# A change to a kernel

A Trainium2 kernel in raw Bass. Each change is traced through the code before it is run; then its result is given, and at the end why.

## The kernel

This version passes the check below. Parts that the changes do not touch are left out, as marked.

~~~python
from contextlib import ExitStack
import concourse.bass as bass
from concourse import mybir
ALU = mybir.AluOpType
ACT = mybir.ActivationFunctionType
AX_X = mybir.AxisListType.X
F32 = mybir.dt.float32
BF16 = mybir.dt.bfloat16
I32 = mybir.dt.int32
P = 128
EPS = 1e-5
TOP_K = 2
def xattn_moe_kernel(nc, x, ctx_in, wq, bq, wo, bo, gate_wt, gate_b, w1, b1, w3, b3, w2, b2,
                     sw1, sb1, sw3, sb3, sw2, sb2, out):
    B, S, D = x.shape
    T = B * S
    NT = T // P
    TB = S // P
    DK = 16
    H = D // DK
    GH = 4
    NG = H // GH
    KC = D // P
    E, _, F = w1.shape
    FC = -(-F // P)
    FL = F - (FC - 1) * P
    MAX_BLOCKS = (T * TOP_K + E * (P - 1)) // P
    assert S == 512 and D == 256 and H == 16 and FL % 32 == 0 and FL < P
    SCALE = float(DK) ** -0.5
# ... lines 30 to 37 stand in the diff
        def sb(name, shape, dt=F32):
            return stack.enter_context(nc.sbuf_tensor(name, shape, dt))
        def sem(name):
            return stack.enter_context(nc.semaphore(name))
        xres = sb("xres", [P, NT, D])
        xn = sb("xn", [P, NT, D])
# ... lines 44 to 47 left out
        ident = sb("ident", [P, P])
        ident_b = sb("ident_b", [P, P], BF16)
        stats = sb("stats", [P, TB, 6])
        mv = sb("mv", [P, TB, 2])
        var = sb("var", [P, TB])
        lnv = sb("lnv", [P, TB])
        y0 = sb("y0", [P, TB])
        newt = sb("newt", [P, TB])
        rstd = sb("rstd", [P, TB])
# ... lines 57 to 65 left out
        sb13_sb = sb("sb13_sb", [P, FC, 2])
        gw_sb = sb("gw_sb", [P, KC, E])
        gb_sb = sb("gb_sb", [P, E])
        W13_N, W2_N, B13_N = E * KC * 2 * F, E * FC * D, E * 2 * F
        QK_N, V_N, PR_N, VG_N = NG * GH * S // 2, NT * D, 8 * S, 2 * TB * GH * 32
        arena = sb("arena", [P, max(W13_N + W2_N + B13_N, 2 * QK_N + V_N + PR_N + VG_N)])
# ... lines 72 to 78 stand in the diff
        v_grp = arena[:, o:o + VG_N].rearrange("p (r j h d) -> p r j h d", r=2, j=TB, h=GH)
        w13_sb = arena[:, 0:W13_N].rearrange("p (e k f) -> p e k f", e=E, k=KC)
        w2_sb = arena[:, W13_N:W13_N + W2_N].rearrange("p (e c d) -> p e c d", e=E, c=FC)
        b13_sb = arena[:, W13_N + W2_N:W13_N + W2_N + B13_N].rearrange("p (e f) -> p e f", e=E)
        PB = [("cst", 2 * TB * D), ("xT", KC * S), ("cT", KC * S), ("kf", KC * S), ("qf", KC * S),
              ("qparts", 3 * KC * S // 2), ("kparts", 3 * KC * S // 2)]
        FB = [("x2T", KC * T), ("lgT", S), ("sa", 2 * S), ("sz", 2 * S), ("shT", FC * S)]
# ... lines 86 to 89 left out
        def carve(parts):
            at, got = 0, {}
# ... lines 92 to 103 left out
        x2T = fb["x2T"].rearrange("p (k t) -> p k t", k=KC)
        lgT = fb["lgT"]
        sh_a = fb["sa"].rearrange("p (r s) -> p r s", r=2)
        sh_z = fb["sz"].rearrange("p (r s) -> p r s", r=2)
        sh_hT = fb["shT"].rearrange("p (c s) -> p c s", c=FC)
# ... lines 109 to 143 left out
        ps = stack.enter_context(nc.psum_tensor("ps", [P, 8, 512], F32))
# ... lines 145 to 151 left out
        s_ew = sem("s_ew")
        s_x = [sem(f"s_x{b}") for b in range(B)]
        s_c = [sem(f"s_c{r}") for r in range(2)]
# ... lines 155 to 160 stand in the diff
        s_cTp = sem("s_cTp")
        s_xTp = sem("s_xTp")
        s_cT = sem("s_cT")
# ... lines 164 to 172 left out
        s_kd = sem("s_kd")
        s_qd = sem("s_qd")
        s_st = [sem(f"s_st{g}") for g in range(NG)]
        s_mrow = [sem(f"s_mrow{g}") for g in range(NG)]
        s_ones = sem("s_ones")
        s_rp = sem("s_rp")
        s_rc = sem("s_rc")
# ... lines 180 to 182 left out
        s_exp = sem("s_exp")
        s_pv = sem("s_pv")
        s_pvc = sem("s_pvc")
        s_vg = sem("s_vg")
        s_norm = sem("s_norm")
        s_gTp = sem("s_gTp")
        s_gT = sem("s_gT")
        s_gp = sem("s_gp")
        s_ge = sem("s_ge")
        s_glp = sem("s_glp")
        s_gl = sem("s_gl")
# ... lines 194 to 200 left out
        s_a1 = sem("s_a1")
        s_z1 = sem("s_z1")
        s_h1 = sem("s_h1")
        s_dn1 = sem("s_dn1")
        s_y1 = sem("s_y1")
# ... lines 206 to 220 left out
        def loop(eng, lo, hi, body):
            with eng.Fori(lo, hi) as i:
                body(i)
        def pairs(eng, n, body):
# ... lines 225 to 230 stand in the diff
        def ring_base(b):
            return PRE + PER + (PER + TB) * (b - 1) if not isinstance(b, int) or b else PRE
        def step_units(g, with_wo, with_s1, with_m):
            units = []
            for t in range(TB):
                if t == 1 and with_m:
                    units.append(("m", 0))
                if with_s1:
# ... lines 239 to 245 left out
        def batch_units(b):
            at, offs = 0, []
# ... lines 248 to 251 left out
        def bank_of(b, k):
            return (ring_base(b if isinstance(b, int) and b == 0 else 1) + k) % 3
        RING_END = ring_base(B - 1) + batch_units(B - 1)[1]
        block = stack.enter_context(nc.Block())
        @block.sync
        def _(sp):
            sp.dma_start(wq_sb[:, :, :], wq.rearrange("(k p) e -> p k e", p=P)).then_inc(s_wq, 16)
            sp.dma_start(bq_sb[:, :], bq.rearrange("(k p) -> p k", p=P)).then_inc(s_bq, 16)
            sp.wait_ge(s_const, 3)
            def load(b, r, n):
# ... lines 262 to 269 stand in the diff
                if b < 2:
                    load(b, b, 0)
                sp.dma_start(xres[:, TB * b:TB * b + TB, :], x_v[b]).then_inc(s_x[b], 16)
            for g in range(NG):
                for j in range(GH):
                    h = GH * g + j
                    sp.dma_start(wo_sb[32 * j:32 * j + DK, g, :], wo[DK * h:DK * h + DK, :]).then_inc(s_wo, 16)
            sp.dma_start(wo_sb[DK:DK + 1, 0, :], bo.rearrange("(a d) -> a d", a=1)).then_inc(s_wo, 16)
# ... lines 278 to 280 left out
            sp.dma_start(sw2_sb[0:FL, FC - 1, :], sw2[(FC - 1) * P:F, :]).then_inc(s_sw, 16)
            sp.dma_start(sw2_sb[FL:FL + 1, FC - 1, :], sb2.rearrange("(a d) -> a d", a=1)).then_inc(s_sw, 16)
            for n, bias in enumerate((sb1, sb3)):
                sp.dma_start(sb13_sb[:, 0:FC - 1, n], bias[0:(FC - 1) * P].rearrange("(c p) -> p c", p=P)).then_inc(s_sw, 16)
                sp.dma_start(sb13_sb[0:FL, FC - 1, n:n + 1], bias[(FC - 1) * P:F].rearrange("(p a) -> p a", a=1)).then_inc(s_sw, 16)
            sp.dma_start(gw_sb[:, :, :], gate_wt.rearrange("(k p) e -> p k e", p=P)).then_inc(s_sw, 16)
            sp.dma_start(gb_sb[:, :], gate_b.rearrange("(a e) -> a e", a=1).to_broadcast([P, E])).then_inc(s_sw, 16)
            sp.dma_start(xs_dram.rearrange("(n p) d -> p n d", p=P),
                         zrow[:, :].rearrange("p (a d) -> p a d", a=1).to_broadcast([P, MAX_BLOCKS, D])).then_inc(s_zero, 16)
# ... lines 290 to 317 stand in the diff
                _, _, _ = kinds(b, 0)
                last = isinstance(b, int) and b == B - 1
                for g in range(NG):
# ... lines 321 to 330 left out
            sp.wait_ge(s_vg, NG * B)
# ... lines 332 to 335 left out
            sp.dma_start(w2_sb[0:FL, :, FC - 1, :], w2[:, (FC - 1) * P:F, :].rearrange("e p d -> p e d")).then_inc(s_ew, 16)
            sp.dma_start(w2_sb[FL:FL + 1, :, FC - 1, :], b2.rearrange("(a e) d -> a e d", a=1)).then_inc(s_ew, 16)
            for n, bias in enumerate((b1, b3)):
                sp.dma_start(b13_sb[:, :, n * F:n * F + F],
                             bias.rearrange("(a e) f -> a e f", a=1).to_broadcast([P, E, F])).then_inc(s_ew, 16)
            sp.wait_ge(s_scat, 16 * TOP_K * NT)
# ... lines 342 to 359 left out
            for j in range(NT):
                sp.wait_ge(s_fin, j + 1)
                sp.dma_start(out_v[j], xres[:, j, :]).then_inc(s_out, 16)
            sp.wait_ge(s_out, 16 * NT)
        @block.gpsimd
        def _(pool):
            chain = [0]
            def link(ins):
                chain[0] += 1
                ins.then_inc(s_pool, 1)
                pool.wait_ge(s_pool, chain[0])
# ... lines 371 to 382 left out
            pool.iota(iota_e[:, :], [[1, E]], base=-E, channel_multiplier=0,
                      allow_small_or_imprecise_dtypes=True).then_inc(s_const, 1)
            pool.iota(iota_n[:, :], [[1, MAX_BLOCKS]], base=0, channel_multiplier=0,
                      allow_small_or_imprecise_dtypes=True).then_inc(s_const, 1)
            pool.iota(iota_c[:, :], [[P, NT]], base=0, channel_multiplier=0,
                      allow_small_or_imprecise_dtypes=True).then_inc(s_const, 1)
            link(pool.memset(tB[:, :, :], 0.0))
            pool.memset(tB[:, :, DK:DK + 1], 1.0).then_inc(s_const, 1)
# ... lines 391 to 397 stand in the diff
                pool.wait_ge(s_vp, 2 * b + 4)
                pool.tensor_tensor(kf[:, :, :], kf[:, :, :], kparts[:, 0, :, :], ALU.subtract).then_inc(s_pool, 1)
                pool.wait_ge(s_pool, 6 + 3 * b)
# ... lines 401 to 404 left out
                split(b)
            def v_group(b, g):
                i = NG * b + g
# ... lines 408 to 414 stand in the diff
            pool.wait_ge(s_route, 1)
            pool.wait_ge(s_zero, 16)
            for j in range(NT):
                for k in range(TOP_K):
                    pool.indirect_dma_start(
                        out=xs_dram, out_offset=bass.IndirectOffsetOnAxis(ap=slot[:, k, j:j + 1], axis=0),
# ... lines 421 to 423 left out
            for j in range(NT):
                if j >= 4:
                    pool.wait_ge(s_fin, j - 3)
                for k in range(TOP_K):
                    pool.indirect_dma_start(
                        out=gath[:, j % 4, k, :], out_offset=None, in_=os_dram,
                        in_offset=bass.IndirectOffsetOnAxis(ap=slot[:, k, j:j + 1], axis=0)).then_inc(s_g[j % 4], 16)
        @block.scalar
        def _(act):
            for s, n in ((s_cT, 2), (s_xT, 2), (s_kf, 2), (s_qf, 2), (s_exp, 2), (s_gT, 2), (s_ge, 1),
                         (s_xbe, 1), (s_h, 2), (s_hT, 1)):
                act.sem_inc(s, n)
            act.wait_ge(s_bq, 16)
            act.activation(bqs_sb[:, :], bq_sb[:, :], ACT.Copy, scale=SCALE).then_inc(s_act, 1)
            def rstd_guess(n):
                act.wait_ge(s_var, n + 1)
# ... lines 440 to 446 stand in the diff
                    act.wait_ge(s_cTp, 2 * b + c + 1)
                    act.activation(cT[:, c, :], ps[:, 2 + c, :], ACT.Copy).then_inc(s_cT, 1)
                act.wait_ge(s_qp, 2 * b + 2)
                for c in range(KC):
                    act.wait_ge(s_xTp, 2 * b + c + 1)
                    act.activation(xT[:, c, :], ps[:, c, :], ACT.Copy).then_inc(s_xT, 1)
# ... lines 453 to 463 left out
            loop(act, 0, B, evac)
            def exps(i):
                for t in range(TB):
                    act.wait_ge(s_pv, TB * i + t + 1)
                    for q in range(2):
                        act.wait_ge(s_s2, 2 * TB * i + 2 * t + q + 1)
                        r = 4 * (t % 2) + 2 * q
# ... lines 471 to 485 stand in the diff
            def shared(b):
                def first(c):
                    n = FC * b + c
                    rows = P if c < FC - 1 else FL
                    act.wait_ge(s_up1, n + 1)
                    act.activation(sh_a[0:rows, c % 2, :], ps[0:rows, 2 * (c % 2), :], ACT.Identity,
                                   bias=sb13_sb[0:rows, c, 0:1]).then_inc(s_a1, 1)
                def silu(c):
                    n = FC * b + c
                    rows = P if c < FC - 1 else FL
                    act.wait_ge(s_z1, n + 1)
                    if c == 0:
                        act.wait_ge(s_dn1, 4 * b + 4)
                    act.activation(sh_hT[0:rows, c, :], sh_z[0:rows, c % 2, :], ACT.Silu).then_inc(s_h1, 1)
                first(0)
                first(1)
                silu(0)
                first(2)
                silu(1)
                silu(2)
            loop(act, 0, B, shared)
            def x_evac(n, par):
                act.wait_ge(s_xbp, n + 3)
                act.wait_ge(s_up, n + 1)
                act.activation(xbT[:, par, :, :], ps[:, 0, 0:D].rearrange("p (k s) -> p k s", k=KC),
                               ACT.Copy).then_inc(s_xbe, 1)
# ... lines 512 to 515 left out
            def h_evac(n, par):
# ... lines 517 to 520 left out
                act.activation(e_hT[0:FL, par, FC - 1, :], ps[0:FL, 5, (FC - 1) * P:FC * P], ACT.Copy).then_inc(s_hT, 1)
# ... lines 522 to 532 left out
                h_evac(n, n % 2)
        @block.vector
# ... lines 535 to 586 stand in the diff
                dve.wait_ge(s_dve, c0 + 2)
                dve.tensor_copy(qparts[:, 1, :, :], qf[:, :, :]).then_inc(s_dve, 1)
                dve.wait_ge(s_dve, c0 + 3)
                dve.tensor_tensor(qparts[:, 2, :, :], qf[:, :, :], qparts[:, 1, :, :], ALU.subtract).then_inc(s_qs, 1)
            loop(dve, 0, B, project)
            at[0] += 3 * B
            STEP = GH * TB + 1 + 3
            A0 = at[0]
            def scores_tile(n, bank, u, par):
                dve.wait_ge(s_rp, n + 1)
                dve.tensor_reduce(nmax[:, par, u:u + 1], ps[:, BR + bank, :], AX_X, ALU.max, negate=True).then_inc(s_rc, 1)
            def max_parts(n, par, last_unit, c0):
                dve.wait_ge(s_rc, 3 + last_unit + 1)
                dve.wait_ge(s_rp, last_unit + 1)
                dve.tensor_copy(mparts[:, 0, :], nmax[:, par, :]).then_inc(s_dve, 1)
                dve.wait_ge(s_dve, c0 + 1)
                dve.tensor_tensor(mparts[:, 1, :], nmax[:, par, :], mparts[:, 0, :], ALU.subtract).then_inc(s_mp, 1)
            def max_rows(n, bank, after):
                dve.wait_ge(s_rp, n + 1)
# ... lines 606 to 622 stand in the diff
            dve.wait_ge(s_const, 11)
            for n in range(2):
                for u in range(GH * TB):
                    k = n * (GH * TB + 1) + u
                    scores_tile(k, k % 3, u, n)
                if n == 0:
                    max_parts(0, 0, GH * TB - 1, A0)
                    m_unit = GH * TB
                    max_rows(m_unit, m_unit % 3, lambda: None)
                    dve.wait_ge(s_mT, 1)
                    dve.sem_inc(s_rc, 1)
            max_parts(1, 1, PRE - 1, A0 + 1)
            A1 = A0 + 2
            def steps(b):
                offs, total = batch_units(b)
                rb = ring_base(b)
                for g in range(NG):
                    i = NG * b + g
                    with_wo, with_s1, with_m = kinds(b, g)
# ... lines 642 to 666 stand in the diff
            steps(0)
            loop(dve, 1, B - 1, steps)
            steps(B - 1)
            normalise(NG * B - 1, NG - 1, A1 + 3 * (NG * B) - 4)
            for j in range(TB):
# ... lines 672 to 688 stand in the diff
                dve.wait_ge(s_dve, c[0])
            def over_e(v):
                return v.rearrange("p (j a) -> p j a", a=1).to_broadcast([P, NT, E])
            def over_j(v):
                return v.rearrange("p (a e) -> p a e", a=1).to_broadcast([P, NT, E])
# ... lines 694 to 700 left out
            for k in range(TOP_K):
                link(dve.reduce_max(rt1[:, :], bia[:, :, :], axis=AX_X))
                link(dve.tensor_tensor(cand[:, :, :], bia[:, :, :], over_e(rt1[:, :]), ALU.is_equal))
                link(dve.tensor_tensor(cand[:, :, :], cand[:, :, :], over_j(iota_e[:, :]), ALU.mult))
                link(dve.tensor_reduce(rt2[:, :], cand[:, :, :], AX_X, ALU.min))
                link(dve.tensor_tensor(oneh[:, k, :, :], over_j(iota_e[:, :]), over_e(rt2[:, :]), ALU.is_equal))
                link(dve.tensor_tensor(cand[:, :, :], sco[:, :, :], oneh[:, k, :, :], ALU.mult))
                link(dve.reduce_sum(rw[:, k, :], cand[:, :, :], axis=AX_X))
                if k + 1 < TOP_K:
# ... lines 710 to 715 stand in the diff
            link(dve.memset(cum[:, 0, :], 0.0))
            for j in range(NT):
                link(dve.tensor_tensor(cum[:, j + 1, :], whole[:, j, :], cum[:, j, :], ALU.add))
            link(dve.tensor_tensor(cmpc[:, :, :],
                                   cum[:, NT, :].rearrange("p (e a) -> p e a", a=1).to_broadcast([P, E, NT]),
                                   iota_c[:, :].rearrange("p (a n) -> p a n", a=1).to_broadcast([P, E, NT]), ALU.is_gt))
# ... lines 722 to 733 left out
            link(dve.tensor_tensor(cand[:, :, :], before, cum[:, 0:NT, :], ALU.add))
            link(dve.tensor_tensor(cand[:, :, :], cand[:, :, :], over_j(off[:, :]), ALU.add))
            for k in range(TOP_K):
# ... lines 737 to 761 stand in the diff
            dve.wait_ge(s_ew, 16 * (3 * E + 4))
            def blocks(n, par):
                ex = dve.value_load(blk[0:1, bass.ds(n, 1)], min_val=0, max_val=E - 1)
                dve.wait_ge(s_up, n + 3)
                dve.tensor_tensor(e_a[:, :], ps[:, 1 + 2 * par, 0:F], b13_sb[:, ex, 0:F], ALU.add).then_inc(s_dve, 1)
                dve.tensor_tensor(e_c[:, :], ps[:, 2 + 2 * par, 0:F], b13_sb[:, ex, F:2 * F], ALU.add).then_inc(s_upc, 1)
                dve.wait_ge(s_dve, A3 + 1 + n)
                dve.wait_ge(s_upc, n + 3)
                dve.wait_ge(s_h, n + 1)
                dve.tensor_tensor(e_z[:, par, :], e_a[:, :], e_c[:, :], ALU.mult).then_inc(s_z, 1)
# ... lines 772 to 786 left out
            for j in range(NT):
                dve.wait_ge(s_g[j % 4], 32 * (j // 4) + 32)
                dve.scalar_tensor_tensor(xres[:, j, :], gath[:, j % 4, 0, :], rw[:, 0, j:j + 1], xres[:, j, :],
                                         ALU.mult, ALU.add).then_inc(s_dve, 1)
                dve.wait_ge(s_dve, A4 + j + 1)
                dve.scalar_tensor_tensor(xres[:, j, :], gath[:, j % 4, 1, :], rw[:, 1, j:j + 1], xres[:, j, :],
                                         ALU.mult, ALU.add).then_inc(s_fin, 1)
        @block.tensor
        def _(pe):
            for s, n in ((s_kp, 2), (s_qp, 2), (s_vp, 2), (s_pv, 2), (s_glp, 1), (s_dn1, 4), (s_xbp, 2),
                         (s_up, 2), (s_hp, 2), (s_o, 2)):
                pe.sem_inc(s, n)
            pe.wait_ge(s_const, 11)
            pe.wait_ge(s_wq, 16)
            def project(b, par, r):
# ... lines 802 to 807 left out
                pe.wait_ge(s_xn, b + 1)
                pe.wait_ge(s_xT, 2 * b + 2)
                for c in range(KC):
                    for j in range(TB):
                        ins = pe.transpose(ps[:, c, P * j:P * j + P], xn_tile(b, j, c), ident[:, :])
                    ins.then_inc(s_xTp, 1)
# ... lines 814 to 834 left out
            def xn_tile(b, j, c):
                return xn[:, TB * b + j, P * c:P * c + P]
# ... lines 837 to 839 left out
            pe.wait_ge(s_qf, 2 + 2 * B)
            pe.wait_ge(s_ones, 3)
# ... lines 842 to 848 stand in the diff
                pe.wait_ge(s_mp, i + 1)
                pe.transpose(ps[0:2 * GH * TB, BR + bank, 0:P // 2].bitcast(BF16),
                             mparts[:, :, :].rearrange("p a b -> p (a b)"), ident_b[:, :]).then_inc(s_rp, 1)
            def out_projection(n, bank, j):
                pe.wait_ge(s_rc, n + 1)
                for g in range(NG):
                    ins = pe.matmul(ps[:, BR + bank, 0:D], aT[:, g, P * j:P * j + P], wo_sb[:, g, :],
                                    start=(g == 0), stop=(g == NG - 1))
                ins.then_inc(s_rp, 1)
            def weighted_sum(i, g, t):
                pe.wait_ge(s_exp, 2 + 2 * TB * i + 2 * t + 2)
                if t == 0:
                    pe.wait_ge(s_pvc, i + 1)
                    pe.wait_ge(s_vg, i + 1)
                for j in range(GH):
                    ins = pe.matmul(ps[32 * j:32 * j + 32, BPV, :], v_grp[:, g % 2, t, j, :],
# ... lines 865 to 871 stand in the diff
                if n == 0:
                    maxima(GH * TB, (GH * TB) % 3, 0)
            def steps(b):
                offs, total = batch_units(b)
                rb = ring_base(b)
                for g in range(NG):
                    i = NG * b + g
                    with_wo, with_s1, with_m = kinds(b, g)
                    k = offs[g]
# ... lines 881 to 893 stand in the diff
                            k += 1
                        if with_s1:
                            for c in range(TB):
                                scores_for_max(rb + k, bank_of(b, k), (g + 2) % NG, t * TB + c)
# ... lines 898 to 902 left out
                    if g == 0 and with_wo:
                        pe.wait_ge(s_norm, NG * b)
                        for j in range(TB):
                            out_projection(rb + k, bank_of(b, k), j)
                            k += 1
            pe.wait_ge(s_wo, 16 * (H + 1))
            steps(0)
# ... lines 910 to 939 stand in the diff
                sel = selb[:, :, :].rearrange("p j e -> p (j e)")
                pe.matmul(ps[:, 4, 0:NT * E], tri[:, :], sel, start=True, stop=True)
                pe.matmul(ps[:, 4, NT * E:2 * NT * E], ones_b[:, :], sel, start=True, stop=True).then_inc(s_cnt, 1)
            def shared(b):
                def up(c):
                    n = FC * b + c
                    rows = P if c < FC - 1 else FL
                    if not (isinstance(b, int) and b == 0 and c < 2):
                        pe.wait_ge(s_z1, n - 1)
                    for half in range(2):
# ... lines 950 to 956 stand in the diff
                pe.wait_ge(s_h1, FC * b + FC)
                pe.wait_ge(s_y1, 2 * b + 1)
                for j in range(TB):
                    for c in range(FC):
                        rows = P if c < FC - 1 else FL + 1
# ... lines 962 to 972 stand in the diff
                pe.wait_ge(s_xbe, n + 1)
                for k in range(KC):
                    ins = pe.transpose(ps[:, 0, P * k:P * k + P], xb[:, par, P * k:P * k + P], ident[:, :])
# ... lines 976 to 978 left out
                for half in range(2):
# ... lines 980 to 983 left out
            def down(n, par):
# ... lines 985 to 987 left out
                for c in range(FC):
                    rows = P if c < FC - 1 else FL
# ... lines 990 to 993 left out
                for c in range(FC):
                    rows = P if c < FC - 1 else FL + 1
# ... lines 996 to 1011 left out
def kernel(**inputs):
    import numpy as _np
# ... lines 1014 to 1017 left out
    arrays, args = {}, []
    for name in _NAMES:
# ... lines 1020 to 1025 stand in the diff
    shape = inputs["x"].shape
    out = nc.dram_tensor("out_x", shape, _mybir.dt.float32, kind="ExternalOutput").ap()
    xattn_moe_kernel(nc, *args, out)
    r = _run(nc, [arrays], core_ids=[0])
    return r.results[0]["out_x"]
~~~

## The check

Each version is built for the chip and then run in the instruction-level simulator with its race detector on. The run must end, and the outputs must be finite and agree with the reference within bounds. A version can fail by a data race, a semaphore race, a deadlock, NaN or inf, wrong values, a read of memory that it has not written, or a refusal by the build. The simulator fills memory that was never written with NaN and refuses most reads of bytes that still belong to an earlier tile.

## Change 1, to the kernel above

~~~diff
--- before.py
+++ after.py
@@ -30,8 +30,8 @@
     x_v = x.rearrange("b (j p) d -> b p j d", p=P)
     ctx_v = ctx_in.rearrange("b (j p) d -> b p j d", p=P)
     out_v = out.rearrange("b (j p) d -> (b j) p d", p=P)
-    q_dram = nc.dram_tensor("q_parts", (B, NG, 3, DK, GH, S), BF16).ap()
-    k_dram = nc.dram_tensor("k_parts", (B, NG, 3, DK, GH, S), BF16).ap()
+    q_dram = nc.dram_tensor("q_parts", (B, 3 * NG, DK, GH * S), BF16).ap()
+    k_dram = nc.dram_tensor("k_parts", (B, 3 * NG, DK, GH * S), BF16).ap()
     xs_dram = nc.dram_tensor("slot_rows", (MAX_BLOCKS * P, D), F32).ap()
     os_dram = nc.dram_tensor("slot_results", (MAX_BLOCKS * P, D), F32).ap()
     with ExitStack() as stack:
@@ -72,7 +72,7 @@
         q_st = arena[:, 0:QK_N].bitcast(BF16).rearrange("p (g h s) -> p g h s", g=NG, h=GH)
         k_st = arena[:, QK_N:2 * QK_N].bitcast(BF16).rearrange("p (g h s) -> p g h s", g=NG, h=GH)
         o = 2 * QK_N
-        v_all = arena[:, o:o + V_N].rearrange("p (j h d) -> p j h d", j=NT, h=H)
+        v_all = arena[:, o:o + V_N].rearrange("p (j g d h) -> p j g d h", j=NT, g=NG, h=GH)
         o += V_N
         probs = arena[:, o:o + PR_N].rearrange("p (r s) -> p r s", r=8)
         o += PR_N
@@ -155,6 +155,7 @@
         s_dve = sem("s_dve")
         s_act = sem("s_act")
         s_pool = sem("s_pool")
+        s_ln = sem("s_ln")
         s_var = sem("s_var")
         s_y0 = sem("s_y0")
         s_xn = sem("s_xn")
@@ -225,6 +226,7 @@
             with eng.Fori(0, n // 2) as r:
                 for par in range(2):
                     body(2 * r + par, par, r)
+        SR = 7 * DK
         PRE = 2 * GH * TB + 1
         PER = NG * (GH * TB + 1)
         BR, BS2, BPV = 0, 3, 7
@@ -262,8 +264,8 @@
                 if n:
                     sp.wait_ge(s_cTp, 2 * (b - 1))
                 sp.dma_start(cst[:, r, :, :], ctx_v[b]).then_inc(s_c[r], 16)
-            sp.sem_inc(s_kd, 16 * 12)
-            sp.sem_inc(s_qd, 16 * 12)
+            sp.sem_inc(s_kd, 16)
+            sp.sem_inc(s_qd, 16)
             for r in range(2):
                 sp.sem_inc(s_os[r], 16)
             for b in range(B):
@@ -290,28 +292,35 @@
             def parts_out(b, par, r):
                 for ready, parts, dram, s in ((s_ks, kparts, k_dram, s_kd), (s_qs, qparts, q_dram, s_qd)):
                     sp.wait_ge(ready, b + 2)
-                    for part in range(3):
-                        for c in range(KC):
-                            for gg in range(2):
-                                sp.dma_start(dram[b, 2 * c + gg, part].rearrange("d h s -> h d s"),
-                                             parts[64 * gg:64 * gg + 64, part, c, :]).then_inc(s, 16)
+                    sp.dma_start(dram[b].rearrange("(n g) d (h s) -> (g d h) n s", g=NG // KC, s=S),
+                                 parts.rearrange("p t k s -> p (t k) s")).then_inc(s, 16)
+            def stacks(b, g):
+                qd, kd = (dram[b].rearrange("(t g) d s -> g t d s", g=NG)[g] for dram in (q_dram, k_dram))
+                for part in range(2):
+                    rows = slice(3 * DK * part, 3 * DK * (part + 1))
+                    sp.dma_start(q_st[rows, g, :, :].rearrange("p h s -> p (h s)"),
+                                 qd[part:part + 1].to_broadcast([3, DK, GH * S])).then_inc(s_st[g], 16)
+                    sp.dma_start(k_st[rows, g, :, :].rearrange("p h s -> p (h s)"), kd).then_inc(s_st[g], 16)
+                rows = slice(6 * DK, 7 * DK)
+                sp.dma_start(q_st[rows, g, :, :].rearrange("p h s -> p (h s)"), qd[2]).then_inc(s_st[g], 16)
+                sp.dma_start(k_st[rows, g, :, :].rearrange("p h s -> p (h s)"), kd[0]).then_inc(s_st[g], 16)
             parts_out(0, 0, 0)
-            for b in range(2, B):
-                load(b, b % 2, 1)
-                parts_out(b - 1, 0, 0)
-            parts_out(B - 1, 0, 0)
-            def stacks(b, g):
-                for dst, dram, rows in ((q_st, q_dram, (0, 0, 0, 1, 1, 2)), (k_st, k_dram, (0, 1, 2, 0, 1, 0))):
-                    for n, part in enumerate(rows):
-                        sp.dma_start(dst[DK * n:DK * n + DK, g, :, :], dram[b, g, part]).then_inc(s_st[g], 16)
-            sp.wait_ge(s_kd, 16 * 12 * (B + 1))
-            sp.wait_ge(s_qd, 16 * 12 * (B + 1))
+            load(2, 0, 1)
+            sp.wait_ge(s_ones, 3)
+            sp.wait_ge(s_kd, 32)
+            sp.wait_ge(s_qd, 32)
             for g in range(NG):
                 stacks(0, g)
+            for b in range(1, B):
+                parts_out(b, 0, 0)
+                if b + 2 < B:
+                    load(b + 2, b % 2, 1)
+            sp.wait_ge(s_kd, 16 * (B + 1))
+            sp.wait_ge(s_qd, 16 * (B + 1))
             def mrow(b, g, n):
                 sp.wait_ge(s_mT, n + 1)
                 for part in range(2):
-                    sp.dma_start(q_st[96 + part:97 + part, g, :, :],
+                    sp.dma_start(q_st[SR + part:SR + part + 1, g, :, :],
                                  mT[GH * TB * part:GH * TB * (part + 1), :]).then_inc(s_mrow[g], 16)
             mrow(0, 0, 0)
             def steps(b):
@@ -391,7 +400,7 @@
             pool.sem_inc(s_ks, 1)
             def split(b):
                 pool.wait_ge(s_kf, 2 * b + 4)
-                pool.wait_ge(s_kd, 16 * 12 * (b + 1))
+                pool.wait_ge(s_kd, 16 * (b + 1))
                 pool.wait_ge(s_pool, 4 + 3 * b)
                 pool.tensor_copy(kparts[:, 0, :, :], kf[:, :, :]).then_inc(s_pool, 1)
                 pool.wait_ge(s_pool, 5 + 3 * b)
@@ -408,7 +417,7 @@
                 if i >= 2:
                     pool.wait_ge(s_pv, TB * (i - 1) + 2)
                 pool.tensor_copy(v_grp[:, g % 2, :, :, 0:DK],
-                                 v_all[:, TB * b:TB * b + TB, GH * g:GH * g + GH, :]).then_inc(s_vg, 1)
+                                 v_all[:, TB * b:TB * b + TB, g, :, :].rearrange("p j d h -> p j h d")).then_inc(s_vg, 1)
             pool.wait_ge(s_v, 2 + 2 * B)
             for i in range(NG * B):
                 v_group(i // NG, i % NG)
@@ -440,7 +449,8 @@
                 act.activation(lnv[:, :], var[:, :], ACT.Ln).then_inc(s_act, 1)
                 act.wait_ge(s_act, n + 2)
                 act.activation(y0[:, :], lnv[:, :], ACT.Exp, scale=-0.5).then_inc(s_y0, 1)
-            loop(act, 0, B, rstd_guess)
+            for n in range(B):
+                rstd_guess(n)
             def evac(b):
                 act.wait_ge(s_kp, 2 * b + 2)
                 for c in range(KC):
@@ -471,15 +481,22 @@
                         act.activation(probs[:, r:r + 2, :], ps[:, BS2 + 2 * q:BS2 + 2 * q + 2, :],
                                        ACT.Exp).then_inc(s_exp, 1)
             act.wait_ge(s_v, 2 + 2 * B)
-            loop(act, 0, NG * B, exps)
-            loop(act, B, 2 * B, rstd_guess)
+            for i in range(NG):
+                exps(i)
+            def exps_and_guess(b):
+                for g in range(NG):
+                    exps(NG * b + g)
+                    if g == 1:
+                        rstd_guess(B - 1 + b)
+            loop(act, 1, B, exps_and_guess)
+            rstd_guess(2 * B - 1)
             def g_evac(b):
                 for c in range(KC):
                     act.wait_ge(s_gTp, 2 * b + c + 1)
-                    act.activation(x2T[:, c, bass.ds(S * b, S)], ps[:, c, :], ACT.Copy).then_inc(s_gT, 1)
+                    act.activation(x2T[:, c, bass.ds(S * b, S)], ps[:, 3 + c, :], ACT.Copy).then_inc(s_gT, 1)
                 act.wait_ge(s_gp, b + 1)
                 act.wait_ge(s_glp, b + 1)
-                act.activation(lgT[0:E, :], ps[0:E, 2, :], ACT.Copy).then_inc(s_ge, 1)
+                act.activation(lgT[0:E, :], ps[0:E, 5, :], ACT.Copy).then_inc(s_ge, 1)
             loop(act, 0, B, g_evac)
             act.wait_ge(s_lsh, 1)
             act.activation(lex[:, :, :], lsh[:, :, :], ACT.Exp).then_inc(s_lex, 1)
@@ -535,52 +552,57 @@
         def _(dve):
             for s, n in ((s_v, 2), (s_qs, 1), (s_rc, 3), (s_pvc, 1), (s_gl, 1), (s_y1, 1), (s_upc, 2), (s_oe, 2)):
                 dve.sem_inc(s, n)
-            dve.memset(k_st[96:98, :, :, :], 1.0).then_inc(s_ones, 1)
+            dve.memset(k_st[96:128, :, :, :], 1.0).then_inc(s_ones, 1)
             for r in range(2):
                 dve.memset(v_grp[:, r, :, :, DK:32], 1.0).then_inc(s_ones, 1)
             N_LN = 2 * TB + 4
-            def layer_norm(n, b, base, arrived):
-                c0 = base + N_LN * b
-                k = [0]
-                def link(ins):
-                    k[0] += 1
-                    ins.then_inc(s_dve, 1)
-                def await_chain():
-                    dve.wait_ge(s_dve, c0 + k[0])
-                arrived()
+            def norm_stats(n, b):
                 for j in range(TB):
-                    link(dve.bn_stats(stats[:, j, :], xres[:, TB * b + j, :]))
-                await_chain()
+                    dve.bn_stats(stats[:, j, :], xres[:, TB * b + j, :]).then_inc(s_ln, 1)
+            def norm_means(n):
                 for j in range(TB):
-                    ins = dve.bn_aggr(mv[:, j, :], stats[:, j, :])
-                    link(ins)
-                await_chain()
+                    dve.bn_aggr(mv[:, j, :], stats[:, j, :]).then_inc(s_ln, 1)
+            def norm_var(n):
+                dve.wait_ge(s_ln, N_LN * n + 2 * TB)
                 dve.tensor_scalar_add(var[:, :], mv[:, :, 1], EPS).then_inc(s_var, 1)
+            def norm_rstd(n):
+                c0 = N_LN * n + 2 * TB
                 dve.wait_ge(s_y0, n + 1)
                 dve.wait_ge(s_var, n + 1)
-                link(dve.tensor_tensor(newt[:, :], y0[:, :], y0[:, :], ALU.mult))
-                await_chain()
-                link(dve.tensor_tensor(newt[:, :], newt[:, :], var[:, :], ALU.mult))
-                await_chain()
-                link(dve.tensor_scalar(newt[:, :], newt[:, :], -0.5, 1.5, ALU.mult, ALU.add))
-                await_chain()
-                link(dve.tensor_tensor(rstd[:, :], newt[:, :], y0[:, :], ALU.mult))
-                await_chain()
+                dve.tensor_tensor(newt[:, :], y0[:, :], y0[:, :], ALU.mult).then_inc(s_ln, 1)
+                dve.wait_ge(s_ln, c0 + 1)
+                dve.tensor_tensor(newt[:, :], newt[:, :], var[:, :], ALU.mult).then_inc(s_ln, 1)
+                dve.wait_ge(s_ln, c0 + 2)
+                dve.tensor_scalar(newt[:, :], newt[:, :], -0.5, 1.5, ALU.mult, ALU.add).then_inc(s_ln, 1)
+                dve.wait_ge(s_ln, c0 + 3)
+                dve.tensor_tensor(rstd[:, :], newt[:, :], y0[:, :], ALU.mult).then_inc(s_ln, 1)
+            def norm_apply(n, b):
+                dve.wait_ge(s_ln, N_LN * (n + 1))
                 for j in range(TB):
                     ins = dve.tensor_scalar(xn[:, TB * b + j, :], xres[:, TB * b + j, :], mv[:, j, 0:1],
                                             rstd[:, j:j + 1], ALU.subtract, ALU.mult)
                 ins.then_inc(s_xn, 1)
+            def layer_norm(n, b):
+                norm_stats(n, b)
+                dve.wait_ge(s_ln, N_LN * n + TB)
+                norm_means(n)
+                norm_var(n)
+                norm_rstd(n)
+                norm_apply(n, b)
             for b in range(B):
-                layer_norm(b, b, 0, lambda: dve.wait_ge(s_x[b], 16))
-            at = [N_LN * B]
+                dve.wait_ge(s_x[b], 16)
+                if b:
+                    dve.wait_ge(s_xn, b)
+                layer_norm(b, b)
+            at = [0]
             def project(b):
                 for half in range(2):
                     dve.wait_ge(s_vp, 2 * b + half + 3)
-                    dve.tensor_copy(v_all[:, bass.ds(TB * b + 2 * half, 2), :, :].rearrange("p j h d -> p (j h d)"),
+                    dve.tensor_copy(v_all[:, bass.ds(TB * b + 2 * half, 2), :, :, :].rearrange("p j g d h -> p (j g d h)"),
                                     ps[:, 2 + half, :]).then_inc(s_v, 1)
-                c0 = N_LN * B + 3 * b
+                c0 = 3 * b
                 dve.wait_ge(s_qf, 2 * b + 4)
-                dve.wait_ge(s_qd, 16 * 12 * (b + 1))
+                dve.wait_ge(s_qd, 16 * (b + 1))
                 dve.tensor_copy(qparts[:, 0, :, :], qf[:, :, :]).then_inc(s_dve, 1)
                 dve.wait_ge(s_dve, c0 + 1)
                 dve.tensor_tensor(qf[:, :, :], qf[:, :, :], qparts[:, 0, :, :], ALU.subtract).then_inc(s_dve, 1)
@@ -606,17 +628,25 @@
                 after()
                 dve.tensor_copy(mT[:, :], ps[0:2 * GH * TB, BR + bank, 0:P // 2].bitcast(BF16)).then_inc(s_mT, 1)
                 dve.wait_ge(s_mT, 1)
-            def normalise(i, g, c0):
+            def outputs_copy(i):
                 dve.wait_ge(s_pv, 2 + TB * i + TB)
                 dve.transpose(tA[:, :, :].rearrange("p a b -> p (a b)"), ps[:, BPV, :]).then_inc(s_pvc, 1)
+            def outputs_rsum(i, c0):
                 dve.wait_ge(s_pvc, i + 2)
                 dve.reciprocal(rsum[:, :], tA[:, :, DK]).then_inc(s_dve, 1)
+            def outputs_scale(i, c0):
                 dve.wait_ge(s_dve, c0 + 1)
                 dve.tensor_tensor(tB[:, :, 0:DK], tA[:, :, 0:DK],
                                   rsum[:, :].rearrange("p (a b) -> p a b", b=1).to_broadcast([P, S // 32, DK]),
                                   ALU.mult).then_inc(s_dve, 1)
+            def outputs_back(i, g, c0):
                 dve.wait_ge(s_dve, c0 + 2)
                 dve.transpose(aT[:, g, :], tB[:, :, :].rearrange("p a b -> p (a b)")).then_inc(s_norm, 1)
+            def normalise(i, g, c0):
+                outputs_copy(i)
+                outputs_rsum(i, c0)
+                outputs_scale(i, c0)
+                outputs_back(i, g, c0)
             def x_one(n, bank, tile, k):
                 dve.wait_ge(s_rp, n + 1)
                 dve.tensor_tensor(xres[:, tile, :], ps[:, BR + bank, 0:D], xres[:, tile, :], ALU.add).then_inc(s_rc, 1)
@@ -642,25 +672,47 @@
                     units = step_units(g, with_wo, with_s1, with_m)
                     c0 = A1 + 3 * i - 2 if with_m else A1 + 3 * i - 3
                     first_step = isinstance(i, int) and i == 0
-                    normed = False
+                    if not first_step and not with_s1:
+                        normalise(i - 1, (g - 1) % NG, c0)
                     for k, (kind, u) in enumerate(units):
                         n = rb + offs[g] + k
                         bank = bank_of(b, offs[g] + k)
-                        if not first_step and not normed and (k == TB or not with_s1):
-                            normalise(i - 1, (g - 1) % NG, c0)
-                            normed = True
                         if kind == "s1":
                             if u == 0:
                                 dve.wait_ge(s_mp, i + 1)
+                                if g == 1 and with_wo:
+                                    dve.wait_ge(s_rc, rb + offs[1] + 3)
+                            if g == 1 and with_wo and u == 10:
+                                dve.wait_ge(s_ln, N_LN * (B - 1 + b) + TB)
                             scores_tile(n, bank, u, g % 2)
+                            if u == 4 and not first_step:
+                                outputs_copy(i - 1)
+                            if u == 5 and not first_step:
+                                outputs_rsum(i - 1, c0)
+                            if u == 6 and not first_step:
+                                outputs_scale(i - 1, c0)
+                            if u == 7 and not first_step:
+                                outputs_back(i - 1, (g - 1) % NG, c0)
+                            if g == 1 and with_wo:
+                                if u == 0:
+                                    norm_stats(B - 1 + b, b - 1)
+                                if u == 10:
+                                    norm_means(B - 1 + b)
+                                if u == 11:
+                                    norm_var(B - 1 + b)
+                            if g == 2 and u == 8 and with_wo:
+                                norm_rstd(B - 1 + b)
+                            if g == 2 and u == 9 and with_wo:
+                                norm_apply(B - 1 + b, b - 1)
                         elif kind == "m":
                             max_rows(n, bank, lambda: dve.wait_ge(s_mrow[g], 32 * (b + 1)))
                             dve.wait_ge(s_mT, i + 2)
                             dve.sem_inc(s_rc, 1)
                         else:
                             x_one(n, bank, TB * (b - 1) + u, k)
-                    if not first_step and not normed:
-                        normalise(i - 1, (g - 1) % NG, c0)
+                    if g == 2 and with_wo and not with_s1:
+                        norm_rstd(B - 1 + b)
+                        norm_apply(B - 1 + b, b - 1)
                     if with_s1:
                         s1_last = max(k for k, (kind, u) in enumerate(units) if kind == "s1")
                         max_parts(i + 2, g % 2, rb + offs[g] + s1_last, c0 + 2)
@@ -672,17 +724,32 @@
                 x_one(RING_END + j, (bank_of(1, 0) + (RING_END - ring_base(1)) + j) % 3, TB * (B - 1) + j, j)
             A2 = A1 + 3 * NG * B - 4 + 2
             dve.wait_ge(s_rc, 3 + RING_END + TB)
-            dve.wait_ge(s_xTp, 2 * B)
-            for b in range(B):
-                layer_norm(B + b, b, A2, lambda: None)
-            c = [A2 + N_LN * B]
+            layer_norm(2 * B - 1, B - 1)
+            c = [A2]
             def logits(b):
                 dve.wait_ge(s_glp, b + 2)
                 dve.tensor_copy(lg[:, bass.ds(TB * b, TB), :],
-                                ps[:, 3, 0:TB * E].rearrange("p (j e) -> p j e", j=TB)).then_inc(s_gl, 1)
+                                ps[:, 6, 0:TB * E].rearrange("p (j e) -> p j e", j=TB)).then_inc(s_gl, 1)
             loop(dve, 0, B, logits)
             dve.wait_ge(s_gl, 1 + B)
             dve.wait_ge(s_sw, 16 * 11)
+            def shared(b):
+                for c in range(FC):
+                    n = FC * b + c
+                    rows = P if c < FC - 1 else FL
+                    dve.wait_ge(s_a1, n + 1)
+                    if not isinstance(b, int) or n >= 2:
+                        dve.wait_ge(s_h1, n - 1)
+                    dve.scalar_tensor_tensor(sh_z[0:rows, c % 2, :], ps[0:rows, 2 * (c % 2) + 1, :],
+                                             sb13_sb[0:rows, c, 1:2], sh_a[0:rows, c % 2, :],
+                                             ALU.add, ALU.mult).then_inc(s_z1, 1)
+                for j in range(TB):
+                    dve.wait_ge(s_dn1, 4 * b + j + 5)
+                    if j % 2 == 1:
+                        tile = TB * b + j - 1
+                        dve.tensor_tensor(xres[:, bass.ds(tile, 2), :],
+                                          ps[:, 6 + j // 2, :].rearrange("p (j d) -> p j d", j=2),
+                                          xres[:, bass.ds(tile, 2), :], ALU.add).then_inc(s_y1, 1)
             def link(ins):
                 c[0] += 1
                 ins.then_inc(s_dve, 1)
@@ -710,6 +777,8 @@
                     link(dve.scalar_tensor_tensor(bia[:, :, :], oneh[:, k, :, :], -3.0e38, bia[:, :, :],
                                                   ALU.mult, ALU.add))
             dve.tensor_tensor(selb[:, :, :], oneh[:, 0, :, :], oneh[:, 1, :, :], ALU.add).then_inc(s_sel, 1)
+            link(dve.memset(sh_hT[96:128, FC - 1, :], 1.0))
+            shared(0)
             dve.wait_ge(s_cnt, 1)
             before = ps[:, 4, 0:NT * E].rearrange("p (j e) -> p j e", j=NT)
             whole = ps[:, 4, NT * E:2 * NT * E].rearrange("p (j e) -> p j e", j=NT)
@@ -737,25 +806,7 @@
                 link(dve.tensor_tensor(lsh[:, :, :], cand[:, :, :], oneh[:, k, :, :], ALU.mult))
                 link(dve.reduce_sum(slotf[:, k, :], lsh[:, :, :], axis=AX_X))
             dve.tensor_copy(slot[:, :, :], slotf[:, :, :]).then_inc(s_route, 1)
-            link(dve.memset(sh_hT[96:128, FC - 1, :], 1.0))
-            def shared(b):
-                for c in range(FC):
-                    n = FC * b + c
-                    rows = P if c < FC - 1 else FL
-                    dve.wait_ge(s_a1, n + 1)
-                    if not isinstance(n, int):
-                        dve.wait_ge(s_h1, n - 1) if c >= 2 else None
-                    dve.scalar_tensor_tensor(sh_z[0:rows, c % 2, :], ps[0:rows, 2 * (c % 2) + 1, :],
-                                             sb13_sb[0:rows, c, 1:2], sh_a[0:rows, c % 2, :],
-                                             ALU.add, ALU.mult).then_inc(s_z1, 1)
-                for j in range(TB):
-                    dve.wait_ge(s_dn1, 4 * b + j + 5)
-                    if j % 2 == 1:
-                        tile = TB * b + j - 1
-                        dve.tensor_tensor(xres[:, bass.ds(tile, 2), :],
-                                          ps[:, 6 + j // 2, :].rearrange("p (j d) -> p j d", j=2),
-                                          xres[:, bass.ds(tile, 2), :], ALU.add).then_inc(s_y1, 1)
-            loop(dve, 0, B, shared)
+            loop(dve, 1, B, shared)
             dve.wait_ge(s_up1, FC * B)
             link(dve.memset(e_hT[96:128, :, FC - 1, :], 1.0))
             A3 = c[0]
@@ -842,7 +893,7 @@
             def scores_for_max(n, bank, slot_, u):
                 j, c = u // TB, u % TB
                 pe.wait_ge(s_rc, n + 1)
-                pe.matmul(ps[:, BR + bank, :], q_st[0:96, slot_, j, P * c:P * c + P], k_st[0:96, slot_, j, :],
+                pe.matmul(ps[:, BR + bank, :], q_st[0:SR, slot_, j, P * c:P * c + P], k_st[0:SR, slot_, j, :],
                           start=True, stop=True).then_inc(s_rp, 1)
             def maxima(n, bank, i):
                 pe.wait_ge(s_rc, n + 1)
@@ -865,7 +916,7 @@
                                     probs[:, 4 * (t % 2) + j, :], start=(t == 0), stop=(t == TB - 1))
                 ins.then_inc(s_pv, 1)
             for n in range(2):
-                pe.wait_ge(s_st[n], 16 * 12)
+                pe.wait_ge(s_st[n], 16 * 6)
                 for u in range(GH * TB):
                     k = n * (GH * TB + 1) + u
                     scores_for_max(k, k % 3, n, u)
@@ -881,13 +932,13 @@
                     pe.wait_ge(s_mrow[g], 32 * (b + 1))
                     if with_s1:
                         b2_ = b if g + 2 < NG else b + 1
-                        pe.wait_ge(s_st[(g + 2) % NG], 16 * 12 * (b2_ + 1))
+                        pe.wait_ge(s_st[(g + 2) % NG], 16 * 6 * (b2_ + 1))
                     for t in range(TB):
                         for q in range(2):
                             pe.wait_ge(s_exp, 2 * TB * i + 2 * t + q + 1)
                             for j in (2 * q, 2 * q + 1):
-                                ins = pe.matmul(ps[:, BS2 + j, :], k_st[0:98, g, j, P * t:P * t + P],
-                                                q_st[0:98, g, j, :], start=True, stop=True)
+                                ins = pe.matmul(ps[:, BS2 + j, :], k_st[0:SR + 2, g, j, P * t:P * t + P],
+                                                q_st[0:SR + 2, g, j, :], start=True, stop=True)
                             ins.then_inc(s_s2, 1)
                         if t == 1 and with_m:
                             maxima(rb + k, bank_of(b, k), i + 1)
@@ -910,30 +961,31 @@
             loop(pe, 1, B - 1, steps)
             steps(B - 1)
             weighted_sum(NG * B - 1, NG - 1, TB - 1)
-            pe.wait_ge(s_norm, NG * B)
-            for j in range(TB):
-                out_projection(RING_END + j, (bank_of(1, 0) + (RING_END - ring_base(1)) + j) % 3, j)
-            pe.wait_ge(s_rc, 3 + RING_END + TB)
+            pe.wait_ge(s_exp, 2 + 2 * TB * NG * B)
             pe.wait_ge(s_sw, 16 * 11)
             def router(b):
                 pe.wait_ge(s_xn, B + b + 1)
                 pe.wait_ge(s_gT, 2 * b + 2)
                 for c in range(KC):
                     for j in range(TB):
-                        ins = pe.transpose(ps[:, c, P * j:P * j + P], xn_tile(b, j, c), ident[:, :])
+                        ins = pe.transpose(ps[:, 3 + c, P * j:P * j + P], xn_tile(b, j, c), ident[:, :])
                     ins.then_inc(s_gTp, 1)
                 pe.wait_ge(s_gT, 2 * b + 4)
                 pe.wait_ge(s_ge, b + 1)
                 for k in range(KC):
-                    ins = pe.matmul(ps[0:E, 2, :], gw_sb[:, k, :], x2T[:, k, S * b:S * b + S],
+                    ins = pe.matmul(ps[0:E, 5, :], gw_sb[:, k, :], x2T[:, k, bass.ds(S * b, S)],
                                     start=(k == 0), stop=(k == KC - 1))
                 ins.then_inc(s_gp, 1)
                 pe.wait_ge(s_ge, b + 2)
                 pe.wait_ge(s_gl, b + 1)
                 for j in range(TB):
-                    ins = pe.transpose(ps[:, 3, E * j:E * j + E], lgT[0:E, P * j:P * j + P], ident[0:E, 0:E])
+                    ins = pe.transpose(ps[:, 6, E * j:E * j + E], lgT[0:E, P * j:P * j + P], ident[0:E, 0:E])
                 ins.then_inc(s_glp, 1)
-            for b in range(B):
+            router(0)
+            pe.wait_ge(s_norm, NG * B)
+            for j in range(TB):
+                out_projection(RING_END + j, (bank_of(1, 0) + (RING_END - ring_base(1)) + j) % 3, j)
+            for b in range(1, B):
                 router(b)
             def counts():
                 pe.wait_ge(s_sel, 1)
@@ -950,7 +1002,7 @@
                         for k in range(KC):
                             ins = pe.matmul(ps[0:rows, 2 * (c % 2) + half, :],
                                             sw13_sb[:, k, F * half + P * c:F * half + P * c + rows],
-                                            x2T[:, k, S * b:S * b + S], start=(k == 0), stop=(k == KC - 1))
+                                            x2T[:, k, bass.ds(S * b, S)], start=(k == 0), stop=(k == KC - 1))
                     ins.then_inc(s_up1, 1)
                 for c in range(FC):
                     up(c)
@@ -962,11 +1014,14 @@
                         ins = pe.matmul(ps[:, 6 + j // 2, D * (j % 2):D * (j % 2) + D], sh_hT[0:rows, c, P * j:P * j + P],
                                         sw2_sb[0:rows, c, :], start=(c == 0), stop=(c == FC - 1))
                     ins.then_inc(s_dn1, 1)
+            pe.wait_ge(s_rc, 3 + RING_END + TB)
+            pe.wait_ge(s_gl, 1 + B)
+            shared(0)
             counts()
-            for b in range(B):
-                shared(b)
+            loop(pe, 1, B, shared)
             pe.wait_ge(s_ew, 16 * (3 * E + 4))
             pe.wait_ge(s_y1, 1 + 2 * B)
+            pe.wait_ge(s_z1, FC * B)
             def up(n, par, r):
                 ex = pe.value_load(blk[0:1, bass.ds(n, 1)], min_val=0, max_val=E - 1)
                 pe.wait_ge(s_xb[par], 16 * r + 16)
@@ -1020,6 +1075,8 @@
         a = _np.asarray(inputs[name])
         if name == "L0_ffn_gate_w":
             a = a.T
+        if name in ("L0_xattn_Wq", "L0_xattn_bq"):
+            a = _np.swapaxes(a.reshape(a.shape[:-1] + (4, 4, 16)), -1, -2).reshape(a.shape)
         a = _np.ascontiguousarray(a)
         arrays[f"in_{name}"] = a
         args.append(nc.dram_tensor(f"in_{name}", a.shape, _mybir.dt.from_np(a.dtype), kind="ExternalInput").ap())
~~~

### Trace

1. Hunks, in order.
   - q_dram/k_dram become (B, 3·NG, DK, GH·S).
   - v_all is viewed as (j g d h).
   - Semaphore s_ln and SR = 112 are new.
   - The s_kd and s_qd seeds become 16.
   - parts_out becomes one DMA per tensor; stacks becomes six DMAs per group; the sync order changes; mrow writes rows 112 and 113.
   - The pool split wait and the v_group view change.
   - Scalar: rstd_guess is unrolled, then interleaved with exps, then called once as `rstd_guess(2 * B - 1)`; g_evac reads banks 3, 4, 5.
   - Vector: the ones memset covers k_st 96:128; layer norm is split and counted on s_ln; normalise is split over u = 4..7; layer norm 2 moves into steps; logits read bank 6; shared(0) and the sh_hT memset move up; the s_xTp wait is removed.
   - Tensor: 112 and 114 contraction rows; s_st counts 16·6; router uses banks 3..6; router(0) goes before the last out_projection; shared(0) goes before counts; a final s_z1 wait is added.
   - Host: Wq and bq columns are permuted from (4,4,16) to (4,16,4).

2. Layout. Partition p of chunk k holds group 2k+p//64, d = (p%64)//4, h = p%4. In dram, (n g) with n = 2t+k gives row 4t+2k+g, which is t·NG+group. The strides of (g d h) are 16·4·S, 4·S and S, which merge into one step of S over 128. v_all is stored (g d h) and v_group turns it into (h d), so wo in head order still fits. The layout holds.

3. Stacks. q rows are q0×3 (0:48), q1×3 (48:96), q2 (96:112); k rows are k0,k1,k2, k0,k1,k2, k0. Seven products result: the old six plus q1·k2. The DMA shapes [48,2048] and [3,16,2048] differ but have equal counts; mrow already copies [16,128] into [1,4,512]. That makes six DMAs, matching `16 * 6`.

4. Do the ones in k_st 96:128 overwrite k0 in rows 96:112? Sync has `sp.wait_ge(s_ones, 3)` before stacks(0, g), and s_ones reaches 3 only after all three memsets. Rows 112 and 113 stay 1.0 and meet the mrow rows.

5. s_kd is seeded with 16; after parts_out(0) it is 32, the value that stacks(0) and split(1) want. load(2) waits s_cTp 2 and is issued ahead of parts_out(1), so project(2) gets its context. load(3) follows parts_out(1), which needs only project(1). No cycle here, with B at least 3 as `load(2, 0, 1)` implies; the setup of B is not printed.

6. s_ln: TB + TB + 4 = 12 = N_LN per norm. norm_means(n) follows the wait for 12n+4, norm_var 12n+8, norm_rstd 12n+9..11, norm_apply 12(n+1). xres is ready for norm_stats in step g=1 through `s_rc, rb + offs[1] + 3` (s_rc is seeded with 3). Can norm_apply overwrite xn that PE still transposes, now that the s_xTp wait is gone? The transposes feed the scalar engine's xT, then s_qf, which PE awaits before any s_rp, and the vector engine has waited on s_rp. Ordered.

7. s_dve counts. Step i=1 has c0 = A1+1: step 0 added one. Each full step adds rsum, scale and max_parts, three. The last normalise base A1+3·NG·B-4 still fits, and A2 is that plus 2. The norms no longer touch s_dve.

8. In-loop guesses. exps_and_guess(b) after g=1 waits s_var B+b. The vector engine gives that at u=11 of step g=1 (PE t=2), which needs no scalar work beyond exps. norm_rstd runs in g=2. kinds is left out; with_wo is taken as true for all g of b ≥ 1, as the `g == 0 and with_wo` test suggests. The loop covers guesses B..2B-2, leaving 2B-1.

9. Tail, scalar engine. Program order is `loop(act, 1, B, exps_and_guess)`, then `rstd_guess(2 * B - 1)`, then `loop(act, 0, B, g_evac)`. The guess begins with `act.wait_ge(s_var, n + 1)`, so it needs s_var = 2B. s_var has no seed, and norm_var raises it once per norm, so the last value comes only from layer_norm(2B-1, B-1).

10. Tail, vector engine. Before `layer_norm(2 * B - 1, B - 1)` stand x_one(RING_END + j) for j = 0..3 and `dve.wait_ge(s_rc, 3 + RING_END + TB)`. x_one waits `s_rp, n + 1`, so it needs PE's out_projection(RING_END + j).

11. Tail, tensor engine. Order is `router(0)`, `pe.wait_ge(s_norm, NG * B)`, out_projection. Inside router(0): s_xn ≥ B+1 is met from step b=1; s_gT ≥ 2 is met by the seed; the transposes go to banks 3 and 4; then `pe.wait_ge(s_gT, 2 * b + 4)` wants 4. s_gT is seeded with 2 and otherwise raised only by g_evac's two activations.

12. Can anything break this? g_evac(0) is behind the guess in the scalar stream; the guess wants s_var 2B; that wants the last x_ones; those want out_projection; that is behind router(0)'s s_gT wait in the tensor stream. Each stream handles its waits in order, so none passes its own blocked wait. With B=4: s_var stops at 7 against 8, s_gT at 2 against 4. The cycle closes with no timing involved. Before the change every out_projection preceded any router, so the cycle is new.

13. Remaining places. Router banks 3..6 are free after s_exp 2+2·TB·NG·B. shared(0) on banks 0..3 and 6, 7 has s_rc and s_gl waits plus the s_gT wait. Bank 4 counts are read before the later z1 increments, and the final `s_z1, FC * B` guards experts. sh_z slot 0 in trip b waits h1 ≥ 3b-1 only, but s_dn1 of the previous trip implies h1 = 3b. These hold but are not reached.

14. Weighing: the layout, counts and races checked above close; nothing printed suggests a build refusal. The three-engine wait cycle at router(0) is met on every schedule, before any output is stored. The forecast is a hang.

Verdict before the run: it deadlocks (chance of passing: 3 in 100).

### Result

The version deadlocked.

~~~text
DeadlockException: Deadlock detected!
simulate(): machine quiescent with 20 timeline(s) still parked — deadlock:
  core 0 I-1107: parked on SemWait { wait: SyncWait { sync_type: semaphore, id: 117, ant_name: Some("s_var"), wait_mode: sem_ge_imm, wait_value: Some(8), wait_reg: None }, receive_overhead_ns: 8 }
  core 0 I-2377: parked on SemWait { wait: SyncWait { sync_type: semaphore, id: 143, ant_name: Some("s_rp"), wait_mode: sem_ge_imm, wait_value: Some(285), wait_reg: None }, receive_overhead_ns: 7 }
[cut]
~~~

## Trying a fix

Step 12 found this cycle. The scalar engine's `s_var` wait for 8 is the guess for norm 2B-1; the vector engine's `s_rp` wait for 285 is the first closing `x_one`, RING_END being 284. The message is cut before the tensor engine's line.

~~~diff
--- before.py
+++ after.py
@@ -490,5 +490,4 @@
                         rstd_guess(B - 1 + b)
             loop(act, 1, B, exps_and_guess)
-            rstd_guess(2 * B - 1)
             def g_evac(b):
                 for c in range(KC):
@@ -498,5 +497,7 @@
                 act.wait_ge(s_glp, b + 1)
                 act.activation(lgT[0:E, :], ps[0:E, 5, :], ACT.Copy).then_inc(s_ge, 1)
-            loop(act, 0, B, g_evac)
+            g_evac(0)
+            rstd_guess(2 * B - 1)
+            loop(act, 1, B, g_evac)
             act.wait_ge(s_lsh, 1)
             act.activation(lex[:, :, :], lsh[:, :, :], ACT.Exp).then_inc(s_lex, 1)
~~~

`g_evac(0)` needs only `router(0)`, whose norm ended inside the steps, and seeded counts; so `router(0)` finishes, the out projections follow, and the last guess gets its `s_var`. `router(0)` keeps its early place. `s_act` and `s_gT` totals are unchanged. `x2T` is written earlier, likely over dead projection buffers, ordered by `s_gTp`. The moved `shared(0)` and its counts have not yet run, so a second fault there is the main risk. Chance of passing: 86 in 100.

The patched version passed the check.

The pass confirms that `g_evac(0)` ahead of the last guess breaks the cycle, and that the moved `shared(0)` and counts run to correct values in the simulator; the patched version was not run on a chip. The lines that carve `x2T` are left out; the passing run raised no fault there. It cures the fault. The guess already depended on all of `router(0)` through `out_projection`, so no wait order is added and nothing of the change is given up. No other printed place needs mending.

## Why change 1 failed

Each engine passes its own waits in program order, so work queued behind a blocked wait cannot release it. The architecture page of the Trainium skill gives each engine its own instruction stream and program counter. Before the change every `out_projection` preceded any router in the tensor stream, so the last guess never depended on `g_evac`. The debugging page of the Trainium skill lists an unsatisfiable set of semaphore waits as a cause of hangs, so a chip would hang too.

The trace in hindsight. Steps 9 to 12 decided it, and they hold. Step 8 assumed with_wo for every g of b ≥ 1 because `kinds` is left out, and step 5 left the setup of B open. The message settles B = 4, and a vector engine that had reached the closing `x_one` calls shows that the in-loop guesses did not block. The patched version passes with the layout, s_ones, s_dve and xn changes of steps 2 to 7 unchanged, so those doubts close for the simulator. Step 13 says that its places are not reached, which is too broad: by step 11 the transposes of `router(0)` into banks 3 and 4 come before the blocked wait. The other places in step 13 were run only with the patch and showed no second fault.

To carry over. When work on one engine is moved ahead of other work, as `router(0)` was here, follow each wait inside it to the engine that supplies it. Check that nothing earlier in that engine's stream needs the work just overtaken, directly or through another engine.
